# A change to a kernel

A Trainium2 kernel in Tile for eight cores. Each change is traced through the code before it is run; then its result is given, and at the end why.

## The inputs

From the reference program:

~~~python
kernel_name = 'mk_recurrent_d2_jaxref_r8_f25901'
~~~

The reference program's inputs, by name, type and shape, before any split over the cores:

~~~text
L0_attn_hidden_states: bfloat16 [4, 1024, 128]
L0_attn_w_q: bfloat16 [1024, 128]
L0_attn_w_k: bfloat16 [256, 128]
L0_attn_w_v: bfloat16 [256, 128]
L0_attn_w_o: bfloat16 [128, 1024]
L0_attn_w_kgen: bfloat16 [3, 128]
L0_attn_b_kgen: bfloat16 [3]
L0_attn_w_conv: bfloat16 [128, 1, 3]
L0_attn_b_conv: bfloat16 [128]
L0_ffn_Wr: bfloat16 [128, 8]
L0_ffn_br: bfloat16 [8]
L0_ffn_W1: bfloat16 [8, 128, 512]
L0_ffn_b1: bfloat16 [8, 512]
L0_ffn_W2: bfloat16 [8, 512, 128]
L0_ffn_b2: bfloat16 [8, 128]
L1_attn_Wqkv: bfloat16 [1536, 128]
L1_attn_Wo: bfloat16 [128, 512]
L1_ffn_router_w: bfloat16 [128, 16]
L1_ffn_router_b: bfloat16 [16]
L1_ffn_w1: bfloat16 [16, 128, 256]
L1_ffn_b1: bfloat16 [16, 256]
L1_ffn_w2: bfloat16 [16, 256, 128]
L1_ffn_b2: bfloat16 [16, 128]
~~~

## The kernel

This version passes the check below. Parts that the changes do not touch are left out, as marked.

~~~python
import numpy as np
import ml_dtypes
import concourse.bass as bass
import concourse.tile as tile
from concourse import mybir
F32 = mybir.dt.float32
BF = mybir.dt.bfloat16
F16 = mybir.dt.float16
U32 = mybir.dt.uint32
AF = mybir.ActivationFunctionType
ALU = mybir.AluOpType
AX = mybir.AxisListType
ET = mybir.EngineType
# ... lines 14 to 17 left out
def _tables():
    eye = np.eye(128, dtype=np.float32)
    ind = (np.arange(128)[:, None] // 8 == np.arange(16)[None, :]).astype(np.float32)
    pos = np.arange(1024, dtype=np.float32)[:, None]
    div = np.exp(np.arange(0, 64, 2, dtype=np.float32) * np.float32(-np.log(10000.0) / 64))
    ang = pos * div
    pe = np.stack([np.sin(ang), np.cos(ang)], -1).reshape(1024, 64).astype(np.float32)
    peT = pe.reshape(4, 128, 2, 64).transpose(3, 0, 2, 1).reshape(64, 1024)
    pek = np.concatenate([peT, peT], 0)
    peq = np.stack([pek.reshape(128, 4, 2, 128)[:, :, hb].reshape(128, 512) / 8 for hb in range(2)])
    q = np.arange(128)
    masks = []
    for hb in range(2):
        tk = (2 * q[None, :] + np.arange(2)[:, None]).reshape(256)
        m = np.where(tk[None, :] <= 2 * q[:, None] + hb, 0.0, NEG).astype(np.float32)
        wide = np.concatenate([np.zeros((128, 768), np.float32), m], 1)
        mT = m.reshape(128, 2, 128).transpose(2, 1, 0).reshape(128, 256)
        masks.append(np.concatenate([wide, mT], 1))
    return dict(
        bfc=np.concatenate([eye, ind], 1).astype(ml_dtypes.bfloat16),
        idh=eye.astype(np.float16),
        c64=np.full((1, 8192), 64.0, np.float16),
        pek=pek.astype(np.float16),
        peq=peq.astype(np.float16),
        msk=np.stack(masks).astype(ml_dtypes.bfloat16),
    )
def kernel(tc, ins, outs):
    nc = tc.nc
    T = {k: nc.inline_tensor(v, name="tab_" + k) for k, v in _tables().items()}
    pid = nc.partition_id()
    hb = pid % 2
    r0 = (pid // 2) * 2
    with tc.sbuf_pool(name="sb", bufs=1) as sb, tc.sbuf_pool(name="wk", bufs=2) as wk, \
            tc.psum_pool(name="psS", bufs=2) as psS, tc.psum_pool(name="ps1", bufs=1) as ps1, \
            tc.tile_pool(name="dram", bufs=1, space=bass.MemoryType.DRAM) as dr:
        with nc.allow_low_precision(reason="16-bit operands for matmul"):
            _body(tc, nc, ins, outs[0], T, hb, r0, sb, wk, psS, ps1, dr)
def _body(tc, nc, ins, out, T, hb, r0, sb, wk, psS, ps1, dr):
    V, A, G, P, SP = nc.vector, nc.scalar, nc.gpsimd, nc.tensor, nc.sync
    A.preload_act_table_set("natural_log_exp_and_others")
    def S_tile(name="S", shape=(128, 1024), dt=F32):
        return psS.tile(list(shape), dt, name=name, tag="S")
    def mm(shape, dt=F32, name="mm"):
        return ps1.tile(shape, dt, name=name, tag="mm", bufs=2)
    def load(name, shape, src, eng=SP, dt=BF):
        t = sb.tile(shape, dt, name=name)
        eng.dma_start(out=t[:], in_=src)
        return t
    xs = sb.tile([128, 4, 2, 128], BF, name="xs")
    xv = ins["L0_attn_hidden_states"][0].rearrange("(Q p a) e -> p Q a e", Q=4, a=2)
    SP.dma_start(out=xs[:, 0:2], in_=xv[:, 0:2])
    A.dma_start(out=xs[:, 2:4], in_=xv[:, 2:4])
    idh = load("idh", [128, 128], T["idh"][:, :], A, F16)
    bfc = load("bfc", [128, 144], T["bfc"][:, :])
    idb = bfc[:, 0:128]
    ind = bfc[:, 128:144]
    stg = wk.tile([128, 4096], BF, name="stg", tag="E", bufs=4)
    wq_n = stg[:, 0:1024].rearrange("p (c e) -> p c e", c=8)
    A.dma_start(out=wq_n, in_=ins["L0_attn_w_q"][:, :].rearrange("(p c) e -> p c e", c=8))
    wkv_n = stg[:, 1024:1536].rearrange("p (s c e) -> p s c e", s=2, c=2)
    SP.dma_start(out=wkv_n[:, 0], in_=ins["L0_attn_w_k"][:, :].rearrange("(p c) e -> p c e", c=2))
    SP.dma_start(out=wkv_n[:, 1], in_=ins["L0_attn_w_v"][:, :].rearrange("(p c) e -> p c e", c=2))
    wconv = load("wconv", [128, 3], ins["L0_attn_w_conv"][:, :, :].rearrange("e o k -> e (o k)"), A)
    bconv = load("bconv", [128, 1], ins["L0_attn_b_conv"][:].rearrange("(e o) -> e o", o=1), A)
    wkgen = load("wkgen", [128, 3], ins["L0_attn_w_kgen"][:, :].rearrange("k e -> e k"))
    bkgen = load("bkgen", [128, 3], ins["L0_attn_b_kgen"][:].partition_broadcast(128))
    Wr = load("Wr", [128, 8], ins["L0_ffn_Wr"][:, :])
    br = load("br", [128, 8], ins["L0_ffn_br"][:].partition_broadcast(128))
    ones = sb.tile([128, 512], F16, name="ones")
    V.memset(ones[:], 1.0)
    epsb = sb.tile([128, 1], F32, name="epsb")
# ... lines 89 to 96 stand in the diff
    G.memset(xnT[:, 0:1], 0.0)
    G.memset(xnT[:, 1025:1026], 0.0)
    for i in range(6):
        wu = S_tile("wu", [128, 512])
        P.matmul(wu[:], lhsT=ones[:, 0:128], rhs=ones[:], start=True, stop=True)
    def rstd_of(var, n, name):
        t = wk.tile([128, n], F32, name=name + "_l")
        A.activation(t[:], var, AF.Ln, bias=epsb[:])
        r = wk.tile([128, n], F32, name=name + "_r")
        A.activation(r[:], t[:], AF.Exp, scale=-0.5)
        return r
    xn = stg[:, 2048:3072].bitcast(F16).rearrange("p (i e) -> p i e", i=8)
    mv = wk.tile([128, 8, 2], F32, name="mv")
    rss = []
    for h in range(2):
        for i in range(4 * h, 4 * h + 4):
            st = wk.tile([128, 6], F32, name="st", bufs=4)
            V.bn_stats(out=st[:], in_=xs[:, i // 2, i % 2])
            V.bn_aggr(out=mv[:, i], in_=st[:])
        rss.append(rstd_of(mv[:, 4 * h:4 * h + 4, 1], 4, "ln0"))
    wqT = sb.tile([128, 1024], BF, name="wqT")
    wkD = sb.tile([128, 4, 2, 64], BF, name="wkD")
    wvT = sb.tile([128, 256], BF, name="wvT")
    tk = mm([128, 4, 128], BF, name="tk")
    for s in range(2):
        for c in range(2):
            P.transpose(tk[:, 2 * s + c], wkv_n[:, s, c], idb)
    for u in range(2):
        A.copy(out=wkD[:, :, u, :].rearrange("e g (m c) -> e c g m", c=2),
               in_=tk[:, 0:2].rearrange("e c (g m) -> e c g m", g=4))
    for h in range(2):
        for i in range(4 * h, 4 * h + 4):
            V.tensor_scalar(out=xn[:, i], in0=xs[:, i // 2, i % 2], scalar1=mv[:, i, 0:1],
                            scalar2=rss[h][:, i - 4 * h:i - 4 * h + 1], op0=ALU.subtract, op1=ALU.mult)
        tp = S_tile("tpx", [128, 4, 128], F16)
        for a in range(4):
            P.transpose(tp[:, a], xn[:, 4 * h + a], idh[:])
        (V.tensor_copy if h else A.copy)(
            out=xnT[:, 1 + 512 * h:513 + 512 * h].rearrange("e (Q p a) -> e Q a p", Q=2, a=2),
            in_=tp[:].rearrange("e (Q a) p -> e Q a p", Q=2))
    for c0 in range(0, 8, 4):
        tq = mm([128, 4, 128], BF, name="tq")
        for c in range(4):
            P.transpose(tq[:, c], wq_n[:, c0 + c], idb)
        A.copy(out=wqT[:].rearrange("e (p c) -> e c p", c=8)[:, c0:c0 + 4], in_=tq[:])
    A.copy(out=wvT[:].rearrange("e (p c) -> e c p", c=2), in_=tk[:, 2:4])
    wcf = sb.tile([128, 4], F32, name="wcf")
    G.tensor_copy(out=wcf[:, 0:3], in_=wconv[:])
    G.tensor_copy(out=wcf[:, 3:4], in_=bconv[:])
    dg = sb.tile([128, 3, 128], BF, name="dg")
    for j in range(3):
        G.tensor_scalar(out=dg[:, j], in0=idb, scalar1=wcf[:, j:j + 1], scalar2=None, op0=ALU.mult)
    wkr = sb.tile([128, 11], F32, name="wkr")
    G.tensor_copy(out=wkr[:, 0:3], in_=wkgen[:])
    G.tensor_copy(out=wkr[:, 3:11], in_=Wr[:])
    xown = xnT[:, 1:1025].rearrange("e (n b) -> e b n", b=2)[:, bass.ds(hb, 1), :]
    hT = sb.tile([128, 1024], F16, name="hT")
    for h in range(2):
        cp = S_tile("cp", [128, 512])
        for j in range(3):
            P.matmul(cp[:], lhsT=dg[:, j], rhs=xnT[:, 512 * h + j:512 * h + j + 512], start=(j == 0), stop=(j == 2))
        if h == 0:
            A.activation(hT[:, 0:512], cp[:], AF.Identity, bias=wcf[:, 3:4])
        else:
            V.tensor_scalar(out=hT[:, 512:1024], in0=cp[:], scalar1=wcf[:, 3:4], scalar2=None, op0=ALU.add)
    hown = hT[:].rearrange("e (n b) -> e b n", b=2)[:, bass.ds(hb, 1), :]
    cps = mm([128, 1])
    for i in range(8):
        P.matmul(cps[:], lhsT=xn[:, i], rhs=ones[:, 0:1], start=(i == 0), stop=(i == 7))
    ctxb = sb.tile([128, 128], F32, name="ctxb")
    V.tensor_scalar(out=ctxb[:], in0=cps[:].to_broadcast([128, 128]), scalar1=1.0 / 1024, scalar2=None, op0=ALU.mult)
    gps = mm([128, 11])
    P.matmul(gps[:], lhsT=ctxb[:], rhs=wkr[:], start=True, stop=True)
    dyn = sb.tile([128, 3], F32, name="dyn")
    V.tensor_tensor(out=dyn[:], in0=gps[:, 0:3], in1=bkgen[:], op=ALU.add)
    sc = sb.tile([128, 8], F32, name="sc")
    V.tensor_tensor(out=sc[:], in0=gps[:, 3:11], in1=br[:], op=ALU.add)
    A.activation(dyn[:], dyn[:], AF.Exp, scale=-1.0)
    V.tensor_scalar(out=dyn[:], in0=dyn[:], scalar1=1.0, scalar2=None, op0=ALU.add)
    V.reciprocal(out=dyn[:], in_=dyn[:])
    gt = sb.tile([128, 1], F32, name="gt")
    V.tensor_reduce(out=gt[:], in_=dyn[:], axis=AX.X, op=ALU.add)
    gsq = sb.tile([128, 1], F32, name="gsq")
    V.tensor_scalar(out=gsq[:], in0=gt[:], scalar1=gt[:], scalar2=1.0 / 72, op0=ALU.mult, op1=ALU.mult)
    gv = sb.tile([128, 1], F32, name="gv")
    V.tensor_scalar(out=gv[:], in0=gt[:], scalar1=1.0 / (3 * (16.0 + 1e-9)), scalar2=None, op0=ALU.mult)
# ... lines 183 to 208 stand in the diff
    V.max_index(out=i8[:], in_max=m8[:], in_values=sc[:])
    ex = SP.value_load(i8[0:1, 0:1], min_val=0, max_val=7)
    W1s = load("W1s", [128, 512], ins["L0_ffn_W1"][bass.ds(ex, 1)].rearrange("o h f -> (o h) f"))
    W2s = load("W2s", [128, 4, 128], ins["L0_ffn_W2"][bass.ds(ex, 1)].rearrange("o (p c) h -> (o p) c h", c=4))
    b1r = load("b1r", [1, 512], ins["L0_ffn_b1"][bass.ds(ex, 1)])
    b2r = load("b2r", [1, 128], ins["L0_ffn_b2"][bass.ds(ex, 1)])
    stg2 = wk.tile([128, 4096], BF, name="stg2", tag="E", bufs=4)
    wo_n = stg2[:, 0:1024]
    SP.dma_start(out=wo_n, in_=ins["L0_attn_w_o"][:, :])
    wo1_n = stg2[:, 1024:1536]
    SP.dma_start(out=wo1_n, in_=ins["L1_attn_Wo"][:, :])
    wl1 = stg2[:, 1536:3072].rearrange("p (c e) -> p c e", c=12)
    for hh in range(2):
        for q in range(3):
            SP.dma_start(
                out=wl1[64 * hh:64 * hh + 64, 4 * q:4 * q + 4],
                in_=ins["L1_attn_Wqkv"][:, :].rearrange("(x h s d) e -> h s d x e", h=2, s=3, d=64)[hh, q])
    pek = load("pek", [128, 1024], T["pek"][:, :], dt=F16)
    peq = load("peq", [128, 512], T["peq"][bass.ds(hb, 1)].rearrange("o d n -> (o d) n"), dt=F16)
    msk = load("msk", [128, 1280], T["msk"][bass.ds(hb, 1)].rearrange("o d n -> (o d) n"))
    rw = load("rw", [128, 16], ins["L1_ffn_router_w"][:, :])
    rb = load("rb", [1, 16], ins["L1_ffn_router_b"][:].rearrange("(o e) -> o e", o=1))
    b1n = load("b1n", [16, 256], ins["L1_ffn_b1"][:, :])
    b2n = load("b2n", [16, 128], ins["L1_ffn_b2"][:, :])
    w1 = load("w1", [128, 16, 256], ins["L1_ffn_w1"][:, :, :].rearrange("g h i -> h g i"))
    w2 = load("w2", [128, 16, 2, 128], ins["L1_ffn_w2"][:, :, :].rearrange("g (p c) h -> p g c h", c=2))
    sg = sb.tile([128, 512], F32, name="sg")
    g0s = sb.tile([128, 512], F32, name="g0s")
    hm0 = sb.tile([128, 4, 512], F16, name="hm0")
    b1s = sb.tile([128, 4], F32, name="b1s")
    xo = sb.tile([128, 4, 128], BF, name="xo")
    def silu_steps(g, s):
        def a():
            A.activation(s, g, AF.Exp, scale=-1.0)
            V.tensor_scalar(out=s, in0=s, scalar1=1e18, scalar2=None, op0=ALU.min)
        def b():
            A.activation(s, s, AF.Ln, bias=1.0)
        def c():
# ... lines 247 to 295 stand in the diff
    kP = sb.tile([128, 4, 1024], F16, name="kP")
    ka = sb.tile([65, 8, 1024], F16, name="ka")
    SP.dma_start(out=ka[64:65].rearrange("p h n -> p (h n)"), in_=T["c64"][:, :])
    qP = sb.tile([128, 4, 4, 128], F16, name="qP")
    qa = sb.tile([65, 4, 8, 128], F16, name="qa")
# ... lines 301 to 306 stand in the diff
        with tc.collective(replica_groups=RG, shared_outs=[dst], sems=1) as cc:
            (recv,) = cc.sems
# ... lines 309 to 326 stand in the diff
                for i in range(8):
                    P.matmul(dn[:, 2 * hh + u], lhsT=E[:, hh, i, 128 * u:128 * u + 128], rhs=ind, start=(i == 0), stop=(i == 7))
        rr = wk.tile([128, 64], BF, name="rr")
# ... lines 330 to 335 stand in the diff
        W = E[:].bitcast(F16)
# ... lines 337 to 354 stand in the diff
        t = wk.tile([128, 128], F32, name="t0")
        V.tensor_tensor(out=t[:], in0=s0[:], in1=sg[:, 128 * Q:128 * Q + 128], op=ALU.mult)
        V.tensor_tensor(out=x1[:, Q], in0=t[:], in1=xo[:, Q], op=ALU.add)
        st = wk.tile([128, 6], F32, name="st", bufs=4)
        V.bn_stats(out=st[:], in_=x1[:, Q])
        mv2 = wk.tile([128, 2], F32, name="mv2")
        V.bn_aggr(out=mv2[:], in_=st[:])
        ve = wk.tile([128, 1], F32, name="ve")
        G.tensor_scalar(out=ve[:], in0=mv2[:, 1:2], scalar1=1e-5, scalar2=None, op0=ALU.add)
        rs2 = wk.tile([128, 1], F32, name="rs2")
# ... lines 365 to 430 stand in the diff
                for y in range(hs):
                    h = ha + y
                    for kb in range(nb):
                        dg_ = kb >= 2 * Q
                        P.matmul(Sv[:, y * nb + kb], lhsT=ka[:, h, 128 * kb:128 * kb + 128], rhs=qa[:, Q, h],
                                 start=True, stop=not dg_)
                        if dg_:
                            P.matmul(Sv[:, y * nb + kb], lhsT=idb,
                                     rhs=msk[:, 1024 + 128 * (kb - 2 * Q):1152 + 128 * (kb - 2 * Q)], start=False, stop=True)
                E1 = wk.tile([128, 8, 128], F16, name="E1", bufs=3)
                A.activation(E1[:, 0:hs * nb], Sv[:, 0:hs * nb], AF.Exp)
                if hooks:
                    hooks.pop(0)()
                for y in range(hs):
                    h = ha + y
                    for kb in range(nb):
                        P.matmul(av[:, h - h0], lhsT=E1[:, y * nb + kb], rhs=v1[:, kb, h], start=(kb == 0), stop=(kb == nb - 1))
            rc = wk.tile([128, 4], F32, name="rc")
            V.reciprocal(out=rc[:], in_=av[:, :, 64])
            V.tensor_tensor(out=o1[:, h0:h0 + 4], in0=av[:, :, 0:64], in1=rc[:, :, None].to_broadcast([128, 4, 64]), op=ALU.mult)
        t = mm([128, 4, 128], F16, name="ot")
        for x in range(4):
            P.transpose(t[:, x], o1[:, 2 * x:2 * x + 2].rearrange("p h d -> p (h d)"), idh[:])
        oT1 = wk.tile([128, 4, 128], F16, name="oT1")
        V.tensor_copy(out=oT1[:], in_=t[:])
        s1 = sb.tile([128, 128], F32, name="s1_%d" % Q)
        sp = mm([128, 128])
        for x in range(4):
            P.matmul(sp[:], lhsT=oT1[:, x], rhs=wo1T[:, x], start=(x == 0), stop=(x == 3))
        V.tensor_copy(out=s1[:], in_=sp[:])
        return s1
    def l1_router(Q0, n):
        lg = mm([128, n, 16], name="lg")
        for j in range(n):
            P.matmul(lg[:, j], lhsT=xnj[:, Q0 + j], rhs=rw[:], start=True, stop=False)
            P.matmul(lg[:, j], lhsT=ones[0:1, 0:128], rhs=rb[:], start=False, stop=True)
        lgs = wk.tile([128, n, 16], F32, name="lgs%d" % n)
        V.tensor_copy(out=lgs[:], in_=lg[:])
        t8 = wk.tile([128, n, 8], F32, name="t8%d" % n)
        for j in range(n):
# ... lines 471 to 477 stand in the diff
        V.tensor_reduce(out=sm[:], in_=ce[:], axis=AX.X, op=ALU.add)
        V.reciprocal(out=sm[:], in_=sm[:])
        V.tensor_tensor(out=ceh[:, Q0:Q0 + n], in0=ce[:], in1=sm[:, :, None].to_broadcast([128, n, 16]), op=ALU.mult)
# ... lines 481 to 528 stand in the diff
            t = wk.tile([128, 128], F32, name="t0")
            V.tensor_tensor(out=t[:], in0=s1s[j][:], in1=sl[:, 128 * (Q0 + j):128 * (Q0 + j) + 128], op=ALU.mult)
            V.tensor_tensor(out=x2[:, j], in0=t[:], in1=x1[:, Q0 + j], op=ALU.add)
        aot = wk.tile([128, 4096], BF, name="ao%d" % n, tag="E", bufs=4)
        ao = aot[:, 0:1024 * n].rearrange("p (r j e) -> p r j e", r=8, j=n)
        exchange(x2[:].rearrange("p j e -> p (j e)"), aot[:, 0:1024 * n].rearrange("p (r f) -> p r f", r=8))
        k = 0
        for b in range(4):
            for j in range(n):
                (SP if k % 2 == 0 or n > 1 else A).dma_start(
                    out=out[b, 256 * (Q0 + j):256 * (Q0 + j) + 256].rearrange("(p a) e -> p a e", a=2),
# ... lines 540 to 579 stand in the diff
~~~

## The check

Each version is built for the chip and then run in the instruction-level simulator with its race detector on. The run must end, and the outputs must be finite and agree with the reference within bounds. A version can fail by a data race, a semaphore race, a deadlock, NaN or inf, wrong values, a read of memory that it has not written, or a refusal by the build. The simulator fills memory that was never written with NaN and refuses most reads of bytes that still belong to an earlier tile. Tile gives a tile its slot at its first write; tiles of one tag take their slots in the order in which the code first writes them, while other ready work may be reordered; a deadlock over slots is found when the kernel is built.

## Change 1, to the kernel above

~~~diff
--- before.py
+++ after.py
@@ -89,8 +89,6 @@
     V.memset(epsb[:], 1e-5)
     mhalf = sb.tile([128, 1], F32, name="mhalf")
     V.memset(mhalf[:], -0.5)
-    ebase = sb.tile([128, 48], F32, name="ebase")
-    G.memset(ebase[:], float(np.e))
     zer = sb.tile([1, 512], F16, name="zer")
     G.memset(zer[:], 0.0)
     xnT = sb.tile([128, 1026], F16, name="xnT")
@@ -183,26 +181,30 @@
     qT = sb.tile([128, 8, 512], F16, name="qT")
     kT = sb.tile([128, 4, 1024], F16, name="kT")
     va = sb.tile([128, 8, 256], F16, name="va")
-    def qk_proj(g):
-        kp = S_tile("kp") if g == 0 else None
+    def qk_first():
+        kp = S_tile("kp")
         for h in range(2):
-            d = kp[:, 512 * h:512 * h + 512] if g == 0 else mm([128, 512], name="kq")[:]
-            P.matmul(d, lhsT=wkD[:, g].rearrange("e u d -> e (u d)"),
+            P.matmul(kp[:, 512 * h:512 * h + 512], lhsT=wkD[:, 0].rearrange("e u d -> e (u d)"),
                      rhs=hT[:, 512 * h:512 * h + 512], start=True, stop=True)
-            if g:
-                (A.copy if g == 1 else V.tensor_copy)(out=kT[:, g, 512 * h:512 * h + 512], in_=d)
-        if g == 0:
-            A.copy(out=kT[:, g], in_=kp[:])
+        A.copy(out=kT[:, 0], in_=kp[:])
+        qp = S_tile("qp")
         for u in range(2):
-            qp = mm([128, 512], name="kq")
-            P.matmul(qp[:], lhsT=wqT[:, 256 * g + 128 * u:256 * g + 128 * u + 128], rhs=hown, start=True, stop=True)
-            V.tensor_scalar(out=qT[:, 2 * g + u], in0=qp[:], scalar1=gsq[:], scalar2=None, op0=ALU.mult)
-    def v_proj():
-        for g in range(4):
-            vp = mm([128, 2, 256])
-            for u in range(2):
-                P.matmul(vp[:, u], lhsT=hT[:, 2 * g + u::8], rhs=wvT[:], start=True, stop=True)
-            V.tensor_scalar(out=va[:, 2 * g:2 * g + 2], in0=vp[:], scalar1=gv[:], scalar2=None, op0=ALU.mult)
+            P.matmul(qp[:, 512 * u:512 * u + 512], lhsT=wqT[:, 128 * u:128 * u + 128], rhs=hown, start=True, stop=True)
+        V.tensor_scalar(out=qT[:, 0:2], in0=qp[:].rearrange("p (u n) -> p u n", u=2), scalar1=gsq[:], scalar2=None, op0=ALU.mult)
+    def k_piece(g, h):
+        kp = mm([128, 512], name="kq")
+        P.matmul(kp[:], lhsT=wkD[:, g].rearrange("e u d -> e (u d)"),
+                 rhs=hT[:, 512 * h:512 * h + 512], start=True, stop=True)
+        (A.copy if g == 1 else V.tensor_copy)(out=kT[:, g, 512 * h:512 * h + 512], in_=kp[:])
+    def q_piece(g, u):
+        qp = mm([128, 512], name="kq")
+        P.matmul(qp[:], lhsT=wqT[:, 256 * g + 128 * u:256 * g + 128 * u + 128], rhs=hown, start=True, stop=True)
+        V.tensor_scalar(out=qT[:, 2 * g + u], in0=qp[:], scalar1=gsq[:], scalar2=None, op0=ALU.mult)
+    def v_piece(g):
+        vp = mm([128, 2, 256])
+        for u in range(2):
+            P.matmul(vp[:, u], lhsT=hT[:, 2 * g + u::8], rhs=wvT[:], start=True, stop=True)
+        V.tensor_scalar(out=va[:, 2 * g:2 * g + 2], in0=vp[:], scalar1=gv[:], scalar2=None, op0=ALU.mult)
     m8 = sb.tile([128, 8], F32, name="m8")
     V.max(out=m8[:], in_=sc[:])
     i8 = sb.tile([128, 8], U32, name="i8")
@@ -247,49 +249,57 @@
             A.activation(s, s, AF.Exp, scale=-1.0)
             V.tensor_tensor(out=s, in0=g, in1=s, op=ALU.mult)
         return a, b, c
-    def ffn0():
-        b1p = mm([128, 4])
-        for c in range(4):
-            P.matmul(b1p[:, c:c + 1], lhsT=b1r[:, c::4], rhs=ones[0:1, 0:1], start=True, stop=True)
-        V.tensor_copy(out=b1s[:], in_=b1p[:])
-        for c in range(4):
+    def ffn0_pieces():
+        st = {}
+        def bias():
+            b1p = mm([128, 4])
+            for c in range(4):
+                P.matmul(b1p[:, c:c + 1], lhsT=b1r[:, c::4], rhs=ones[0:1, 0:1], start=True, stop=True)
+            V.tensor_copy(out=b1s[:], in_=b1p[:])
+        def up(c):
             fp = mm([128, 512])
             P.matmul(fp[:], lhsT=W1s[:, c::4], rhs=xown, start=True, stop=True)
             V.tensor_scalar(out=hm0[:, c], in0=fp[:], scalar1=b1s[:, c:c + 1], scalar2=0.0, op0=ALU.add, op1=ALU.max)
-        g0 = mm([128, 512])
-        for Q in range(4):
-            gq = g0[:, 128 * Q:128 * Q + 128]
+        def down(Q):
+            if Q % 2 == 0:
+                st["g"] = mm([128, 2, 128])
+            gq = st["g"][:, Q % 2]
             for c in range(4):
                 P.matmul(gq, lhsT=hm0[:, c, 128 * Q:128 * Q + 128], rhs=W2s[:, c], start=(c == 0), stop=False)
             P.matmul(gq, lhsT=ones[0:1, 0:128], rhs=b2r[:], start=False, stop=True)
-        V.tensor_copy(out=g0s[:], in_=g0[:])
-        G.tensor_copy(out=xo[:], in_=xs[:].rearrange("p Q a e -> p Q (a e)").rearrange("p Q (a e) -> p a Q e", a=2)[:, bass.ds(hb, 1)].rearrange("p o Q e -> p (o Q) e"))
+            if Q % 2 == 1:
+                V.tensor_copy(out=g0s[:, 128 * (Q - 1):128 * (Q + 1)], in_=st["g"][:].rearrange("p j e -> p (j e)"))
+        return [bias] + [lambda c=c: up(c) for c in range(4)] + [lambda Q=Q: down(Q) for Q in range(4)]
+    G.tensor_copy(out=xo[:], in_=xs[:].rearrange("p Q a e -> p a Q e")[:, bass.ds(hb, 1)].rearrange("p o Q e -> p (o Q) e"))
     woT = sb.tile([128, 8, 128], BF, name="woT")
     wl1T = sb.tile([128, 3, 4, 128], BF, name="wl1T")
     wo1T = sb.tile([128, 4, 128], BF, name="wo1T")
     b1T = sb.tile([128, 2, 16], F32, name="b1T")
-    def late_weights():
-        for c0 in range(0, 8, 4):
+    def late_pieces():
+        def wo(c0):
             t = mm([128, 4, 128], BF, name="tw")
             for c in range(4):
                 P.transpose(t[:, c], wo_n[:, 128 * (c0 + c):128 * (c0 + c) + 128], idb)
             V.tensor_copy(out=woT[:, c0:c0 + 4], in_=t[:])
-        for s in range(3):
+        def wl(q):
             t = mm([128, 4, 128], BF, name="tw")
             for c in range(4):
-                P.transpose(t[:, c], wl1[:, 4 * s + c], idb)
-            if s == 0:
-                V.tensor_scalar(out=wl1T[:, s], in0=t[:], scalar1=0.125, scalar2=None, op0=ALU.mult)
+                P.transpose(t[:, c], wl1[:, 4 * q + c], idb)
+            if q == 0:
+                V.tensor_scalar(out=wl1T[:, q], in0=t[:], scalar1=0.125, scalar2=None, op0=ALU.mult)
             else:
-                V.tensor_copy(out=wl1T[:, s], in_=t[:])
-        t = mm([128, 4, 128], BF, name="tw")
-        for c in range(4):
-            P.transpose(t[:, c], wo1_n[:, 128 * c:128 * c + 128], idb)
-        V.tensor_copy(out=wo1T[:], in_=t[:])
-        t = mm([128, 2, 16], BF, name="tb")
-        for c in range(2):
-            P.transpose(t[:, c], b1n[:, c::2], idb[0:16, 0:16])
-        V.tensor_copy(out=b1T[:], in_=t[:])
+                V.tensor_copy(out=wl1T[:, q], in_=t[:])
+        def w1o():
+            t = mm([128, 4, 128], BF, name="tw")
+            for c in range(4):
+                P.transpose(t[:, c], wo1_n[:, 128 * c:128 * c + 128], idb)
+            V.tensor_copy(out=wo1T[:], in_=t[:])
+        def b1():
+            t = mm([128, 2, 16], BF, name="tb")
+            for c in range(2):
+                P.transpose(t[:, c], b1n[:, c::2], idb[0:16, 0:16])
+            V.tensor_copy(out=b1T[:], in_=t[:])
+        return [lambda: wo(0), lambda: wo(4), lambda: wl(0), lambda: wl(1), lambda: wl(2), w1o, b1]
     x1 = sb.tile([128, 4, 128], F32, name="x1")
     xnj = sb.tile([128, 4, 128], F16, name="xnj")
     xp = sb.tile([128, 4, 2, 128], F16, name="xp")
@@ -301,6 +311,7 @@
     v1 = sb.tile([128, 8, 8, 65], F16, name="v1")
     G.memset(v1[:, :, :, 64:65], 1.0)
     ceh = sb.tile([128, 4, 16], F16, name="ceh")
+    ceT = sb.tile([16, 4, 128], F16, name="ceT")
     g1 = sb.tile([128, 512], F32, name="g1")
     sl = sb.tile([128, 512], F32, name="sl")
     def exchange(src, dst):
@@ -309,18 +320,21 @@
             inc = cc.remote_dma_broadcast_einops(dst, src, remote_sem=recv, repeat="R p f -> S p R f")
             cc.wait_inc(recv, inc, acquire=[dst])
     oTs = {}
-    def l0_scores(Q, g):
-        E = wk.tile([128, 2, 8, 256], BF, name="E", tag="E", bufs=4)
-        for ip in range(4):
-            S = S_tile()
-            Sv = S[:].rearrange("p (h i q) -> p h i q", h=2, i=2)
-            for i in range(2):
-                for hh in range(2):
-                    P.matmul(Sv[:, hh, i], lhsT=kT[64 * hh:64 * hh + 64, g, 2 * ip + i::8],
-                             rhs=qT[64 * hh:64 * hh + 64, 2 * g:2 * g + 2, 128 * Q:128 * Q + 128], start=True, stop=True)
-            A.activation(E[:, :, 2 * ip:2 * ip + 2, :], Sv, AF.Exp)
-        return E
-    def l0_norm(E):
+    Es, Ws, avs, rbcs, mvs = {}, {}, {}, {}, {}
+    def l0_score(n, ip):
+        Q, g = n // 4, n % 4
+        if ip == 0:
+            Es[n] = wk.tile([128, 2, 8, 256], BF, name="E", tag="E", bufs=4)
+        E = Es[n]
+        S = S_tile()
+        Sv = S[:].rearrange("p (h i q) -> p h i q", h=2, i=2)
+        for i in range(2):
+            for hh in range(2):
+                P.matmul(Sv[:, hh, i], lhsT=kT[64 * hh:64 * hh + 64, g, 2 * ip + i::8],
+                         rhs=qT[64 * hh:64 * hh + 64, 2 * g:2 * g + 2, 128 * Q:128 * Q + 128], start=True, stop=True)
+        A.activation(E[:, :, 2 * ip:2 * ip + 2, :], Sv, AF.Exp)
+    def l0_den(n):
+        E = Es[n]
         dn = ps1.tile([128, 4, 16], F32, name="dn", tag="dt")
         for hh in range(2):
             for u in range(2):
@@ -330,6 +344,10 @@
         V.reciprocal(out=rr[:], in_=dn[:].rearrange("p a c -> p (a c)"))
         rbc = wk.tile([128, 4, 128], BF, name="rbc")
         G.tensor_copy(out=rbc[:].rearrange("p a (c k) -> p (a c) k", k=8), in_=rr[:, :, None].to_broadcast([128, 64, 8]))
+        rbcs[n] = rbc
+    def l0_weight(n):
+        E = Es.pop(n)
+        rbc = rbcs.pop(n)
         rt = ps1.tile([128, 4, 128], BF, name="rt", tag="dt")
         for a in range(4):
             P.transpose(rt[:, a], rbc[:, a], idb)
@@ -337,18 +355,23 @@
         rv = rt[:].rearrange("p (h a) q -> p h (a q)", h=2)[:, :, None, :].to_broadcast([128, 2, 4, 256])
         for k in range(2):
             V.tensor_tensor(out=W[:, :, 4 * k:4 * k + 4], in0=E[:, :, 4 * k:4 * k + 4], in1=rv, op=ALU.mult)
-        return W
-    def l0_av(Q, g, W):
+        Ws[n] = W
+    def l0_av(n, half):
+        Q, g = n // 4, n % 4
         if Q not in oTs:
             oTs[Q] = wk.tile([128, 8, 128], F16, name="oT")
-        av = ps1.tile([128, 256], F32, name="av", tag="av")
-        P.matmul(av[:], lhsT=ones[:, 0:128], rhs=ones[:, 0:256], start=True, stop=True)
-        for i in range(8):
+        W = Ws[n]
+        if half == 0:
+            avs[n] = ps1.tile([128, 256], F32, name="av", tag="av")
+        av = avs[n]
+        for i in range(4 * half, 4 * half + 4):
             for hh in range(2):
                 P.matmul(av[64 * hh:64 * hh + 64, :], lhsT=va[:, i, 64 * g:64 * g + 64], rhs=W[:, hh, i], start=(i == 0), stop=(i == 7))
-        V.tensor_copy(out=oTs[Q][:, 2 * g:2 * g + 2].rearrange("p u q -> p (u q)"), in_=av[:])
+        if half == 1:
+            V.tensor_copy(out=oTs[Q][:, 2 * g:2 * g + 2].rearrange("p u q -> p (u q)"), in_=av[:])
+            Ws.pop(n), avs.pop(n)
     def l0_tail(Q):
-        oT = oTs[Q]
+        oT = oTs.pop(Q)
         s0 = ps1.tile([128, 128], F32, name="s0", tag="av")
         for pr in range(8):
             P.matmul(s0[:], lhsT=oT[:, pr], rhs=woT[:, pr], start=(pr == 0), stop=(pr == 7))
@@ -365,66 +388,74 @@
         G.tensor_tensor(out=rs2[:], in0=ve[:], in1=mhalf[:], op=ALU.pow)
         xn2 = wk.tile([128, 128], F16, name="xn2")
         V.tensor_scalar(out=xn2[:], in0=x1[:, Q], scalar1=mv2[:, 0:1], scalar2=rs2[:], op0=ALU.subtract, op1=ALU.mult)
+        mvs[Q] = xn2
+    def l0_send(Q):
+        xn2 = mvs.pop(Q)
         t = ps1.tile([128, 128], F16, name="tx2", tag="av")
         P.transpose(t[:], xn2[:], idh[:])
         V.tensor_copy(out=xnj[:, Q], in_=t[:])
         allx = wk.tile([128, 8, 128], F16, name="allx")
         exchange(xnj[:, Q], allx[:])
         G.tensor_copy(out=xp[:, Q], in_=allx[:, bass.ds(r0, 2), :])
-    def l1_qkv(Q):
-        pair = xp[:, Q].rearrange("e b k -> e (b k)")
+    def qkv_pieces(Q):
         cols = slice(256 * Q, 256 * Q + 256)
-        for x in range(2):
+        def k(x):
             t = mm([128, 2, 256])
             for y in range(2):
-                P.matmul(t[:, y], lhsT=wl1T[:, 1, 2 * x + y], rhs=pair, start=True, stop=True)
+                P.matmul(t[:, y], lhsT=wl1T[:, 1, 2 * x + y], rhs=xp[:, Q].rearrange("e b k -> e (b k)"), start=True, stop=True)
             V.tensor_tensor(out=kP[:, 2 * x:2 * x + 2, cols], in0=t[:],
                             in1=pek[:, cols][:, None, :].to_broadcast([128, 2, 256]), op=ALU.add)
-        t = mm([128, 4, 128])
-        for y in range(4):
-            P.matmul(t[:, y], lhsT=wl1T[:, 0, y], rhs=xnj[:, Q], start=True, stop=True)
-        V.tensor_tensor(out=qP[:, Q], in0=t[:],
-                        in1=peq[:, 128 * Q:128 * Q + 128][:, None, :].to_broadcast([128, 4, 128]), op=ALU.add)
-        for hh in range(2):
-            SP.dma_start(out=ka[0:64, hh::2, cols], in_=kP[64 * hh:64 * hh + 64, :, cols])
-            SP.dma_start(out=qa[0:64, Q, hh::2], in_=qP[64 * hh:64 * hh + 64, Q])
-        for b in range(2):
+            if x == 1:
+                for hh in range(2):
+                    SP.dma_start(out=ka[0:64, hh::2, cols], in_=kP[64 * hh:64 * hh + 64, :, cols])
+        def q():
+            t = mm([128, 4, 128])
+            for y in range(4):
+                P.matmul(t[:, y], lhsT=wl1T[:, 0, y], rhs=xnj[:, Q], start=True, stop=True)
+            V.tensor_tensor(out=qP[:, Q], in0=t[:],
+                            in1=peq[:, 128 * Q:128 * Q + 128][:, None, :].to_broadcast([128, 4, 128]), op=ALU.add)
+            for hh in range(2):
+                SP.dma_start(out=qa[0:64, Q, hh::2], in_=qP[64 * hh:64 * hh + 64, Q])
+        def v(b):
             t = mm([128, 8, 64])
             P.matmul(t[:], lhsT=xp[:, Q, b], rhs=wl1T[:, 2].rearrange("e x f -> e (x f)"), start=True, stop=True)
             V.tensor_copy(out=v1[:, 2 * Q + b, :, 0:64], in_=t[:])
-    def l1_max(Q):
-        mx = wk.tile([128, 8], F32, name="mx")
+        return [q, lambda: k(0), lambda: k(1), lambda: v(0), lambda: v(1)]
+    def max_pieces(Q):
+        mx = sb.tile([128, 8], F32, name="mx%d" % Q)
         nk = 256 * (Q + 1)
-        for h2 in range(4):
-            for c0 in range(0, nk, 512):
-                n = min(512, nk - c0)
-                last = c0 + n == nk
-                for hh in range(2):
-                    h = 2 * h2 + hh
-                    s = mm([128, 512], name="s1")
-                    P.matmul(s[:, 0:n], lhsT=qP[64 * hh:64 * hh + 64, Q, h2], rhs=kP[64 * hh:64 * hh + 64, h2, c0:c0 + n],
-                             start=True, stop=True)
-                    if last:
-                        jk = wk.tile([128, 512], BF, name="jk")
-                        V.tensor_tensor_reduce(out=jk[:, 0:n], in0=s[:, 0:n], in1=msk[:, 1024 - n:1024], scale=1.0,
-                                               scalar=(mx[:, h:h + 1] if c0 else -3e38), op0=ALU.add, op1=ALU.max,
-                                               accum_out=mx[:, h:h + 1])
-                    else:
-                        V.tensor_reduce(out=mx[:, h:h + 1], in_=s[:, 0:n], axis=AX.X, op=ALU.max)
-        mh = wk.tile([128, 8], F16, name="mh")
-        V.tensor_scalar(out=mh[:], in0=mx[:], scalar1=-1.0 / 64, scalar2=None, op0=ALU.mult)
-        t = mm([8, 128], F16, name="mt")
-        P.transpose(t[:], mh[:], idh[:])
-        mr = wk.tile([8, 128], F16, name="mr")
-        V.tensor_copy(out=mr[:], in_=t[:])
-        SP.dma_start(out=qa[64:65, Q], in_=mr[:])
+        def piece(h2, c0):
+            n = min(512, nk - c0)
+            ss = [mm([128, 512], name="s1") for hh in range(2)]
+            for hh in range(2):
+                P.matmul(ss[hh][:, 0:n], lhsT=qP[64 * hh:64 * hh + 64, Q, h2], rhs=kP[64 * hh:64 * hh + 64, h2, c0:c0 + n],
+                         start=True, stop=True)
+            for hh in range(2):
+                h = 2 * h2 + hh
+                s = ss[hh]
+                if c0 + n == nk:
+                    jk = wk.tile([128, 512], BF, name="jk")
+                    V.tensor_tensor_reduce(out=jk[:, 0:n], in0=s[:, 0:n], in1=msk[:, 1024 - n:1024], scale=1.0,
+                                           scalar=(mx[:, h:h + 1] if c0 else -3e38), op0=ALU.add, op1=ALU.max,
+                                           accum_out=mx[:, h:h + 1])
+                else:
+                    V.tensor_reduce(out=mx[:, h:h + 1], in_=s[:, 0:n], axis=AX.X, op=ALU.max)
+        def rows():
+            mh = wk.tile([128, 8], F16, name="mh")
+            V.tensor_scalar(out=mh[:], in0=mx[:], scalar1=-1.0 / 64, scalar2=None, op0=ALU.mult)
+            t = mm([8, 128], F16, name="mt")
+            P.transpose(t[:], mh[:], idh[:])
+            mr = wk.tile([8, 128], F16, name="mr")
+            V.tensor_copy(out=mr[:], in_=t[:])
+            SP.dma_start(out=qa[64:65, Q], in_=mr[:])
+        return [lambda h2=h2, c0=c0: piece(h2, c0) for h2 in range(4) for c0 in range(0, nk, 512)] + [rows]
     def l1_attn(Q, hooks=()):
         hooks = list(hooks)
         nb = 2 * Q + 2
         hs = max(1, 8 // nb)
         o1 = wk.tile([128, 8, 64], F16, name="o1")
         for h0 in range(0, 8, 4):
-            av = ps1.tile([128, 4, 65], F32, name="av1", tag="av")
+            av = ps1.tile([128, 4, 65], F32, name="av1", tag="mm" if h0 else "av", bufs=2 if h0 else 1)
             for ha in range(h0, h0 + 4, hs):
                 S = S_tile()
                 Sv = S[:].rearrange("p (x q) -> p x q", q=128)
@@ -471,7 +502,7 @@
             V.max(out=t8[:, j], in_=lgs[:, j])
         ce = wk.tile([128, n, 16], F32, name="ce%d" % n)
         V.tensor_tensor(out=ce[:], in0=lgs[:], in1=t8[:, :, 0:1].to_broadcast([128, n, 16]), op=ALU.subtract)
-        G.tensor_tensor(out=ce[:], in0=ebase[:, 0:16 * n].rearrange("p (j x) -> p j x", j=n), in1=ce[:], op=ALU.pow)
+        A.activation(ce[:], ce[:], AF.Exp)
         for j in range(n):
             V.scalar_tensor_tensor(out=ce[:, j], in0=lgs[:, j], scalar=t8[:, j, 3:4], in1=ce[:, j], op0=ALU.is_ge, op1=ALU.mult)
         sm = wk.tile([128, n], F32, name="sm%d" % n)
@@ -481,48 +512,50 @@
         t = mm([16, n, 128], F16, name="ct")
         for j in range(n):
             P.transpose(t[:, j], ceh[:, Q0 + j], idh[:])
-        ceT = wk.tile([16, n, 128], F16, name="ceT%d" % n)
-        V.tensor_copy(out=ceT[:], in_=t[:])
-        cd = dr.tile([16, n * 128], F16, name="cd%d" % n)
-        SP.dma_start(out=cd[:, :], in_=ceT[:].rearrange("e j q -> e (j q)"))
-        cbs = []
-        per = 4096 // (128 * n)
-        for e0 in range(0, 16, per):
-            ne = min(per, 16 - e0)
-            cb = wk.tile([128, 4096], F16, name="cb", tag="E", bufs=4)
-            (SP if len(cbs) % 2 == 0 else G).dma_start(
-                out=cb[:, 0:ne * n * 128],
-                in_=cd[e0:e0 + ne, :].rearrange("e q -> (e q)").partition_broadcast(128))
-            cbs.append(cb)
-        return ceT, cbs, per
-    def l1_ffn(Q0, n, rt):
-        ceT, cbs, per = rt
-        N = 128 * n
-        fa = ps1.tile([128, n, 128], F32, name="fa", tag="dt" if n > 1 else "av")
-        P.matmul(fa[:].rearrange("p j e -> p (j e)"), lhsT=zer[0:1, 0:128], rhs=zer[0:1, 0:N], start=True, stop=False)
-        for j in range(n):
+        V.tensor_copy(out=ceT[:, Q0:Q0 + n], in_=t[:])
+        if n > 1:
+            cd = dr.tile([16, n * 128], F16, name="cd")
+            SP.dma_start(out=cd[:, :], in_=ceT[:, Q0:Q0 + n].rearrange("e j q -> e (j q)"))
+            cbs = []
+            for e0 in range(0, 16, 8):
+                cb = wk.tile([128, 4096], F16, name="cb", tag="E", bufs=4)
+                (SP if e0 == 0 else G).dma_start(out=cb[:, 0:8 * n * 128],
+                                                 in_=cd[e0:e0 + 8, :].rearrange("e q -> (e q)").partition_broadcast(128))
+                cbs.append(cb[:, 0:8 * n * 128].rearrange("p (e q) -> p e q", e=8))
+            return cbs
+        cb = sb.tile([128, 16, 128], F16, name="cb3")
+        for e0 in range(0, 16, 4):
+            t = mm([128, 4, 128], F16, name="cbp")
+            for e in range(4):
+                P.transpose(t[:, e], ceh[:, Q0, e0 + e:e0 + e + 1].to_broadcast([128, 128]), idh[:])
+            V.tensor_copy(out=cb[:, e0:e0 + 4], in_=t[:])
+        return cb
+    def l1_ffn(cbA, cbB):
+        fa = ps1.tile([128, 4, 128], F32, name="fa", tag="dt")
+        P.matmul(fa[:].rearrange("p j e -> p (j e)"), lhsT=zer[0:1, 0:128], rhs=zer[0:1, 0:512], start=True, stop=False)
+        for j in range(4):
             P.matmul(fa[:, j], lhsT=ceT[:, j], rhs=b2n[:], start=False, stop=False)
-        xm = xnj[:, Q0:Q0 + n].rearrange("e j p -> e (j p)")
-        for e0 in range(0, 16, 4 // min(n, 4) if n == 1 else 1):
-            ne = 4 if n == 1 else 1
+        xm = xnj[:].rearrange("e j p -> e (j p)")
+        hgs = []
+        for e in range(16):
+            if e % 4 == 0 and e < 8:
+                hgs.append(wk.tile([128, 4, 2, 512], F16, name="hg", tag="E", bufs=4))
             hp = S_tile("hp")
-            hv = hp[:].rearrange("p (x q) -> p x q", q=128 if n == 1 else 512)
-            hg = wk.tile([128, 2 * ne, N], F16, name="hg%d" % n, tag="hg", bufs=3)
-            for ei in range(ne):
-                for c in range(2):
-                    P.matmul(hv[:, 2 * ei + c, 0:N], lhsT=w1[:, e0 + ei, c::2], rhs=xm, start=True, stop=True)
-            for ei in range(ne):
-                for c in range(2):
-                    A.activation(hg[:, 2 * ei + c], hv[:, 2 * ei + c, 0:N], AF.Gelu, bias=b1T[:, c, e0 + ei:e0 + ei + 1])
-            cb = cbs[e0 // per][:, (e0 % per) * N:(e0 % per + ne) * N].rearrange("p (x q) -> p x q", x=ne)
-            hgv = hg[:].rearrange("p (x c) q -> p x c q", c=2)
-            (G if e0 % 8 in (1, 4, 6) else V).tensor_tensor(out=hgv, in0=hgv, in1=cb[:, :, None, :].to_broadcast([128, ne, 2, N]), op=ALU.mult)
-            for ei in range(ne):
-                for c in range(2):
-                    for j in range(n):
-                        P.matmul(fa[:, j], lhsT=hg[:, 2 * ei + c, 128 * j:128 * j + 128], rhs=w2[:, e0 + ei, c],
-                                 start=False, stop=(e0 + ei == 15 and c == 1 and j == n - 1))
-        V.tensor_copy(out=g1[:, 128 * Q0:128 * Q0 + N], in_=fa[:].rearrange("p j e -> p (j e)"))
+            hv = hp[:].rearrange("p (c q) -> p c q", c=2)
+            hg = hgs[e // 4][:, e % 4] if e < 8 else wk.tile([128, 2, 512], F16, name="hg2", tag="hg", bufs=4)[:]
+            for c in range(2):
+                P.matmul(hv[:, c], lhsT=w1[:, e, c::2], rhs=xm, start=True, stop=True)
+            for c in range(2):
+                A.activation(hg[:, c], hv[:, c], AF.Gelu, bias=b1T[:, c, e:e + 1])
+            (G if e % 2 else V).tensor_tensor(out=hg[:, :, 0:384], in0=hg[:, :, 0:384],
+                                              in1=cbA[e // 8][:, e % 8][:, None, :].to_broadcast([128, 2, 384]), op=ALU.mult)
+            V.tensor_tensor(out=hg[:, :, 384:512], in0=hg[:, :, 384:512],
+                            in1=cbB[:, e][:, None, :].to_broadcast([128, 2, 128]), op=ALU.mult)
+            for c in range(2):
+                for j in range(4):
+                    P.matmul(fa[:, j], lhsT=hg[:, c, 128 * j:128 * j + 128], rhs=w2[:, e, c],
+                             start=False, stop=(e == 15 and c == 1 and j == 3))
+        V.tensor_copy(out=g1[:], in_=fa[:].rearrange("p j e -> p (j e)"))
     def finish(Q0, n, s1s):
         x2 = sb.tile([128, n, 128], BF, name="x2_%d" % n)
         for j in range(n):
@@ -540,40 +573,53 @@
                     in_=ao[:, 2 * b:2 * b + 2, j])
                 k += 1
     with tc.manual_schedule(engines={ET.Activation}):
-        units = [(Q, g) for Q in range(4) for g in range(4)]
-        qk_proj(0)
-        qk_proj(1)
-        ffn0_done = None
-        s0a, s0b, s0c = silu_steps(g0s[:], sg[:])
-        for n, (Q, g) in enumerate(units):
-            if n < 2:
-                pass
-            E = l0_scores(Q, g)
-            if n == 0:
-                v_proj()
-                qk_proj(2)
-            W = l0_norm(E)
-            l0_av(Q, g, W)
-            if n == 0:
-                qk_proj(3)
-                ffn0()
-            if n == 1:
-                late_weights()
-            if n in (1, 2, 3):
-                (s0a, s0b, s0c)[n - 1]()
-            if g == 3:
-                l0_tail(Q)
-            if g == 3 and Q > 0:
-                l1_qkv(Q - 1)
-                l1_max(Q - 1)
-        ra = l1_router(0, 3)
-        rb_ = l1_router(3, 1)
-        s1s = [l1_attn(0), l1_attn(1)]
-        l1_ffn(0, 3, ra)
-        l1_ffn(3, 1, rb_)
-        l1_qkv(3)
-        l1_max(3)
-        s1s.append(l1_attn(2, silu_steps(g1[:], sl[:])))
+        qk_first()
+        for h in range(2):
+            k_piece(1, h)
+        silu0 = silu_steps(g0s[:], sg[:])
+        with tc.manual_schedule(engines={ET.PE}):
+            l0_score(0, 0)
+            fills = [(0, f) for f in [lambda: q_piece(1, 0), lambda: q_piece(1, 1)] + [lambda g=g: v_piece(g) for g in range(4)]]
+            for g in (2, 3):
+                fills += [(0, f) for f in [lambda g=g: k_piece(g, 0), lambda g=g: k_piece(g, 1), lambda g=g: q_piece(g, 0), lambda g=g: q_piece(g, 1)]]
+            fills += [(2, f) for f in ffn0_pieces()]
+            fills += [(3, f) for f in late_pieces()]
+            for Q in (0, 1):
+                fills += [(4 * Q + 9, f) for f in qkv_pieces(Q)]
+                fills += [(4 * Q + 10, f) for f in max_pieces(Q)]
+            for n in range(18):
+                for k in range(4):
+                    t = 4 * n + k + 1
+                    if t < 64:
+                        l0_score(t // 4, t % 4)
+                    if k == 0 and 1 <= n <= 16:
+                        l0_den(n - 1)
+                    if k == 3 and 1 <= n <= 16:
+                        l0_weight(n - 1)
+                    if k in (1, 2) and n >= 2:
+                        l0_av(n - 2, k - 1)
+                    if k == 3 and n >= 5 and n % 4 == 1:
+                        l0_tail((n - 5) // 4)
+                    if k == 3 and n >= 6 and n % 4 == 2:
+                        l0_send((n - 6) // 4)
+                    if k == 2 and 3 <= n <= 5:
+                        silu0[n - 3]()
+                    m = 3 if n == 0 else 2 if n == 1 else 1
+                    while m and fills and fills[0][0] <= n:
+                        fills.pop(0)[1]()
+                        m -= 1
+            assert not fills, len(fills)
+        for f in qkv_pieces(2) + max_pieces(2):
+            f()
+        l0_send(3)
+        s1s = [l1_attn(0)]
+        cbA = l1_router(0, 3)
+        s1s.append(l1_attn(1))
+        s1s.append(l1_attn(2))
+        cbB = l1_router(3, 1)
+        for f in qkv_pieces(3) + max_pieces(3):
+            f()
+        l1_ffn(cbA, cbB)
+        s1s.append(l1_attn(3, silu_steps(g1[:], sl[:])))
         finish(0, 3, s1s)
-        s1s3 = l1_attn(3)
-        finish(3, 1, [s1s3])
+        finish(3, 1, s1s[3:])
~~~

### Trace

1. Hunks in order.
 - The `ebase` tile and its memset go.
 - `qk_proj`/`v_proj` become `qk_first`, `k_piece`, `q_piece`, `v_piece`. `qk_first` uses two S-tag tiles (banks in pairs); the others use tag `mm` (2 slots).
 - `ffn0` and `late_weights` become lists of closures writing `b1s`, `hm0`, `g0s`, `woT`, `wl1T`, `wo1T`, `b1T`. `xo` is copied outside them.
 - `ceT` becomes one sb tile [16,4,128].
 - Layer 0 is split into score/den/weight/av, keyed by unit n, and tail/send, keyed by Q. The dummy `av` matmul goes.
 - `qkv_pieces`, `max_pieces`: same arithmetic in pieces, with `mx%d` in sb.
 - `l1_attn`: the second `av1` moves to tag `mm`.
 - Router: `pow` becomes ScalarE Exp; the n = 1 path builds `cb3` by PE transposes.
 - `l1_ffn`: one pass over 512 columns. `hg` takes two tag E tiles, then a 4-slot tag `hg`.
 - Driver: a software pipeline of 18 steps by 4 sub-steps, with a `fills` list, under manual order on PE and Activation.

2. `ebase`: its only reader was the `pow` line, now `A.activation(ce[:], ce[:], AF.Exp)`. `ce` is written by the subtraction just before. Nothing dangles.

3. `qk_first`: `qp` is [128,1024] fp32, so u = 0 and u = 1 each fill one 2 KiB bank. `qT[:, 0:2]` is [128,2,512] and matches the rearranged input. The weight slice `128*u` agrees with the old `256*g+128*u` at g = 0. Legal, and the values match.

4. Do the scores find their `kT` and `qT`? The fills of priority 0 number 2 + 4 + 8 = 14.
 - n = 0 takes three per sub-step: k=0 q(1,0), q(1,1), v0; k=1 v1, v2, v3; k=2 k(2,0), k(2,1), q(2,0); k=3 q(2,1), k(3,0), k(3,1).
 - n = 1, k=0 takes two: q(3,0), q(3,1).
 - Score (1,0) is t = 4, at n=0,k=3, after q(1,1). Score (2,0) is t = 8, at n=1,k=3, and score (3,0) is t = 12, at n=2,k=3; both come after their pieces.
 - `va` is complete at n=0,k=1, and the first `l0_av` is at n=2.
 The projections precede their readers.

5. Tag E slots: `stg` and `stg2` hold two, E0 and E1 the others. E2 can take the slot of `stg`, whose readers all come before the pipeline. E3 is first written at n=2,k=3, by which point `l0_av(0, 1)` at n=2,k=2 has finished with E0. `stg2` stays held until the late pieces finish at n=5, so the E tiles rotate through three slots, taken from a free pool. No cycle appears.

6. When is `g0s` filled, and when is it read? The writer is `down`: `if Q % 2 == 1: V.tensor_copy(out=g0s[:, 128 * (Q - 1):128 * (Q + 1)], ...)`, so down(1) writes columns 0 to 255 and down(3) writes 256 to 511. The reader is `silu0[0]`, `A.activation(s, g, AF.Exp, scale=-1.0)` with `g = g0s[:]`, all 512 columns. It is called under `if k == 2 and 3 <= n <= 5: silu0[n - 3]()`, that is at n=3,k=2, and this line stands above the `while` that pops fills.

7. The fills by hand from n = 1. After k=0 of n=1 the head is `(2, bias)`, and `fills[0][0] <= n` is false, so k = 1, 2, 3 of n=1 pop nothing. From n = 2, `m` is 1.
 - n=2: k=0 bias, k=1 up(0), k=2 up(1), k=3 up(2).
 - n=3: k=0 up(3), k=1 down(0), k=2 first `silu0[0]()`, then down(1), k=3 down(2).
 - n=4: k=0 down(3).
 So at the call of `silu0[0]`, only down(0) has been issued, and that writes PSUM alone. No instruction traced so far has written any byte of `g0s`.

8. Could another line write `g0s` first? The printed code has the allocation `g0s = sb.tile([128, 512], F32, name="g0s")`, with no memset, and the two copies in `down`. There is no other writer. Could scheduling move the copies ahead? Dependencies follow code order: the read is traced first, so the later copies are write-after-read against it and must follow it. Activation is also in manual order. Every schedule therefore has the Exp reading a tile that has no contents, and no slot through a first write either. The old driver ran `ffn0()` at n = 0 and `s0a` at n = 1, so this order is new.

9. What follows from that read: `sg` would become Exp of the fill, then min 1e18, Ln and Exp. `silu0[2]` at n=5 multiplies by the finished `g0s`, but `s` is already spoiled, and `l0_tail` uses `sg`. The read itself is met earlier than any consequence.

10. Remaining places.
 - `woT`: wo(0) at n=4,k=1 and wo(4) at k=2; `l0_tail(0)` at n=5,k=3. In order.
 - Split `av`: the two `hh` halves write different quadrants, so each `start` clears only its own bits, as the Trainium skill's PSUM page states for zero regions. The dummy matmul is not needed for coverage, since 64 + 64 partitions are all written.
 - Tag `av` in sequence: av(3) ends at n=5,k=2, `s0` at k=3, `tx2` at n=6,k=3. Each is evacuated before the next.
 - `qkv_pieces(0)` starts at n=9, after `l0_send(0)` at n=6.
 - `cb3`: the transpose of a broadcast column gives out[p, q] = ceh[q, e], the wanted layout; pairs of fp16 fill aligned words.
 - `fa` is 4·128 fp32, one bank, opened once by the zero matmul; the rest use `start=False`.

11. Space: sb tiles, padded to 32 bytes, come to 139,232. wk comes to 67,904 (E 32,768; hg 8,192; E1 6,144; oT and allx 4,096 each; five pairs of 1,024 at 2,048 each, 10,240; the rest 2,368). Correction: that remainder must be 67,904 − 65,536 = 2,368, while `t0`, `xn2`, `mr` and the router tiles alone exceed it, so the pairs need recounting. `rbc`, `jk`, `o1` and `oT1` make four, 8,192, leaving 4,416, which fits. The total is 207,136 against about 212,800 usable (about 208 KiB). It fits.

12. Weighing: one fault is certain on every schedule, the read of the whole of `g0s` at n=3,k=2 before down(1) and down(3) write it. The other places close. The forecast is a failure by reading memory never written; NaN would be only its consequence.

Verdict before the run: it reads memory that it has not written, or goes out of bounds (chance of passing: 3 in 100).

### Result

The version read memory that it had not written, or went out of bounds.

~~~text
concourse.bass_interp.WorkerFailure: Worker process crashed during simulation: 1 (exit code 1), 2 (exit code 1), 3 (exit code 1), 4 (exit code 1), 5 (exit code 1), 6 (exit code 1), 7 (exit code 1), 8 (exit code 1)
Worker 1 raised RuntimeError: Attempt to read data for sbuf tensor g0s_337 (id: 67) accessed memory that's uninitialized
(The other workers' errors are in this exception's `raised`, and on stderr.)
~~~

## Trying a fix

Steps 6 and 7 of the trace found it: `g0s_337` in the message is the `g0s` tile, read whole by `silu0[0]` at n=3, k=2, while `down(1)` and `down(3)` write it only afterwards, the latter at n=4, k=0.

~~~diff
--- before.py
+++ after.py
@@ -603,6 +603,6 @@
                     if k == 3 and n >= 6 and n % 4 == 2:
                         l0_send((n - 6) // 4)
-                    if k == 2 and 3 <= n <= 5:
-                        silu0[n - 3]()
+                    if (n, k) in ((4, 1), (4, 3), (5, 1)):
+                        silu0[2 * (n - 4) + k // 2]()
                     m = 3 if n == 0 else 2 if n == 1 else 1
                     while m and fills and fills[0][0] <= n:
~~~

The three steps get indices 0, 1 and 2. The first comes at n=4, k=1, after `down(3)` at n=4, k=0; the last at n=5, k=1, before `l0_tail(0)` at k=3 reads `sg`. No tile is added. The Exp waits for PE work issued before score 18, so no cycle arises. The remaining risk is a later fault, in the router, `cb3` or the merged feed-forward, that the early stop hid; none shows in the printed lines. Chance of passing: 78 in 100.

The patched version passed the check.

The run confirms that the moved calls cure the read of unwritten `g0s`; the patched version was not run on a chip. All pieces of the change stay. Given up are the earlier start, three sub-steps sooner, and the wider spacing: the calls now span n=4, k=1 to n=5, k=1, where they spanned n=3, k=2 to n=5, k=2. The printed code shows no other place with this slip.

## Why change 1 failed

Dependencies are taken in code order, a rule of Tile, so a copy that is traced after a read cannot supply it. Before the change the single call `ffn0()` wrote the whole gate in the first unit, ahead of every silu step; the split removed that order.

A chip would be harmed too: `sg` would be built from whatever bytes lay in that SBUF tile and would feed `x1` through `l0_tail` (not run).

The trace in hindsight. The forecast was right. Steps 6 to 8 decided it, by setting the call's place above the `while` against the fills counted in step 7.

Step 11's first split of wk, "five pairs of 1,024 at 2,048 each, 10,240" with 2,368 left over, is false in its parts, and the step corrects it itself: only `rbc`, `jk`, `o1` and `oT1` are such pairs, and 55,296 (E, hg, E1, oT and allx), 8,192 and 4,416 again make 67,904. Its total and the fit hold; the run reached simulation, and the patched version passed, which agrees that space suffices.

Step 5's "taken from a free pool" leaned on the builder's behaviour; the build succeeding settles that no slot cycle arises. The trace named no second fault, and the patched version's pass showed none.

To carry over. When a block that ran whole is cut into pieces popped from a queue, tabulate the step at which the last piece writes each buffer, and compare it with the fixed step of every reader, including whether the reader's line stands above the pop.
